# A change to a kernel

A Trainium2 kernel in raw Bass. Each change is traced through the code before it is run; then its result is given, and at the end why.

## The inputs

From the reference program:

~~~python
kernel_name = 'mk_flamingo_gated_d2_seqx_r4_74d05b'
~~~

The reference program's inputs, by name, type and shape:

~~~text
x: float32 [8, 256, 256]
ctx_512: float32 [8, 120, 128]
g_xattn: float32 [2]
g_ffn: float32 [2]
L0_xattn_Wq: float32 [256, 256]
L0_xattn_bq: float32 [256]
L0_xattn_Wk: float32 [128, 256]
L0_xattn_bk: float32 [256]
L0_xattn_Wv: float32 [128, 256]
L0_xattn_bv: float32 [256]
L0_ffn_gate_w: float32 [12, 256]
L0_ffn_expert_bias: float32 [12]
L0_ffn_w1: float32 [8, 512, 256]
L0_ffn_w2: float32 [8, 256, 512]
L1_xattn_Wq: float32 [256, 256]
L1_xattn_bq: float32 [256]
L1_xattn_Wk: float32 [128, 256]
L1_xattn_bk: float32 [256]
L1_xattn_Wv: float32 [128, 256]
L1_xattn_bv: float32 [256]
L1_xattn_Wo: float32 [256, 256]
L1_xattn_bo: float32 [256]
L1_ffn_weight: float32 [256, 256]
L1_ffn_bias: float32 [256]
~~~

## The kernel

This version passes the check below. Parts that the changes do not touch are left out, as marked.

~~~python
import itertools
from contextlib import ExitStack
import concourse.bass as bass
import numpy as np
from concourse import mybir
ALU = mybir.AluOpType
ACT = mybir.ActivationFunctionType
AX = mybir.AxisListType.X
F32, F32R, BF16, F16, I32 = (mybir.dt.float32, mybir.dt.float32r, mybir.dt.bfloat16, mybir.dt.float16,
                             mybir.dt.int32)
P = 128
B, S, D = 8, 256, 256
# ... lines 13 to 18 stand in the diff
WE = C * FF + FC * D
CHUNK = 512
CHUNKS = E_FFN * WE // CHUNK
LOADS = 8
PER_LOAD = CHUNKS // LOADS
BLOCKS = 2 * TILES + E_FFN - 1
PAIRS = (BLOCKS + 1) // 2
Y_ROWS, ZEROS = 1 + 2 * TILES * P + 2 * P, 4 * CHUNK
HEADS, DK = 16, 16
NB = 4
NX = 4
HG = HEADS // NB
EPS = 1e-5
GATES = 32
FP8_MAX = 448.0
EXPONENT, HALF_BIT, LEAST = 0x7F800000, 0x00400000, 1.5 * 2.0 ** 14
BLOCK_UP, HALF_BLOCK = 1.5 * 2.0 ** 23 * P, (P - 1) / 2
class Chain:
    def __init__(self, eng, sem, tick):
        self.eng, self.sem, self.tick, self.n, self.seen = eng, sem, tick, 0, 0
    def mark(self, ins):
        ins.then_inc(self.sem, 1)
        self.n = self.n + 1
        self.seen += 1
    def settle(self):
        self.eng.wait_ge(self.sem, self.n)
    def settle_apart(self):
        wait_apart(self.eng, self.sem, self.n, self.tick)
def wait(eng, sem, value):
    if not isinstance(value, int) or value > 0:
        eng.wait_ge(sem, value)
def wait_apart(eng, sem, value, tick):
    wait(eng, sem, value)
    if not isinstance(value, int):
        eng.sem_inc(tick, 1)
def cols(i, n):
    return slice(i * n, i * n + n) if isinstance(i, int) else bass.ds(i * n, n)
def build(nc, x, ctxT, wq0T, wk0, wv0, bq0, bk0, bv0, gateT, gbias, wmoe, wq1, wk1, wv1, wo1,
          bq1, bk1, bv1, bo1, wfT, bf, gains, c_ident, c_tri, c_count, c_token, c_head, out):
    ctx = ExitStack()
    with ctx:
        HB = B // 2 * LK
        def sb(name, shape, dt=F32, stack=ctx):
            return stack.enter_context(nc.sbuf_tensor(name, shape, dt))
        def sem(name):
# ... lines 64 to 72 stand in the diff
        gain = sb("gain", [P, 4])
        ones = sb("ones", [3, P])
# ... lines 75 to 80 stand in the diff
        blk_i = sb("blk_i", [P, PAIRS], I32)
# ... lines 82 to 86 left out
        stat1 = sb("stat1", [P, U, 6])
# ... lines 88 to 94 stand in the diff
        wo1_sb = sb("wo1_sb", [P, C, D])
# ... lines 96 to 119 left out
        wh = sb("wh", [P, E_FFN * WE], F32R, moe)
# ... lines 121 to 127 left out
        before = sb("before", [P, E_FFN, E_FFN], F32, con)
        token = sb("token", [P, 2 * TILES], F32, con)
        logit = sb("logit", [P, TILES * E_ALL], F32, con)
        att = ExitStack()
# ... lines 132 to 138 left out
        gbias_sb = sb("gbias_sb", [P, U * E_ALL], F32, att)
# ... lines 140 to 145 left out
        wsum = sb("wsum", [P, C], F32, att)
        wless = sb("wless", [P, C], F32, att)
        spread0 = sb("spread0", [P, 2, U, P], F32, att)
        lowest = sb("lowest", [P, 2, U], F32, att)
# ... lines 150 to 156 stand in the diff
        eq = sb("eq", V3, F32, rt)
        cand = sb("cand", V3, F32, rt)
        left = sb("left", V3, F32, rt)
        hot = sb("hot", [P, 2, TILES, E_ALL], F32, rt)
# ... lines 161 to 183 left out
        unused = sb("unused", [P, BLOCKS], F32, rt)
# ... lines 185 to 191 stand in the diff
        gate = sb("gate", [P, 2, FF], F32, ex_)
# ... lines 193 to 199 stand in the diff
        moe.close()
        xn_sb = sb("xn_sb", [P, TILES * D])
# ... lines 202 to 211 left out
        yg = sb("yg", [P, 2, 2, U, D])
        stat2 = sb("stat2", [P, U, 6])
# ... lines 214 to 216 left out
        rstd2 = sb("rstd2", [P, 2, U])
        stat3 = sb("stat3", [P, U, 6])
# ... lines 219 to 221 left out
        rstd3 = sb("rstd3", [P, 2, U])
        xq2 = sb("xq2", [P, 2, U, D])
# ... lines 224 to 246 left out
        zf = sb("zf", [P, 2, 2 * D], BF16)
        of = sb("of", [P, 4, 2 * D])
        def sems(names):
            return [sem(name) for name in names.split()]
        (ctx_in, x0_in, x_in, x_late_in, gate_in, con_in, wk_in, wq_in, wv_in, id_in, cst_in, wf_in, l1_in) = sems(
            "ctx_in x0_in x_in x_late_in gate_in con_in wk_in wq_in wv_in id_in cst_in wf_in l1_in")
        (set_up, gain_ok, act_tick, dve_tick, pool_tick, dve_own, pool_own) = sems(
            "set_up gain_ok act_tick dve_tick pool_tick dve_own pool_own")
        p1_mm, p1_act = sems("p1_mm p1_act")
        (merge_pe, merge_act, merge_dve, kq_done, kq_ok, v0_done, v0_ok) = sems(
            "merge_pe merge_act merge_dve kq_done kq_ok v0_done v0_ok")
        WKT, MERGED, BIASES, GATE_SUM = 1, 2, 3, 4
# ... lines 259 to 274 stand in the diff
         y_half, act_half, pe_half, dve_half, pool_half) = sems(
            "x2_ok st2_ok var2_ok rstd2_ok xn2_ok xt_done xt_ok q_done q_ok ql_ok kp_ok know_ok v_ok sel_ok "
            "s_done max_ok nmx_ok nt_done nmT_ok st_done e_ok pv_done2 vT_ok w_done o_ok ot_done oT_ok bo_ok bv_done wo_done "
            "x3_ok var3_ok rstd3_ok xn3_ok amax_ok vT_last xc3_last rowmax_ok "
            "y_half act_half pe_half dve_half pool_half")
        (red_ok, red_done, scale_ok, scale2_ok, one2_ok, sxn_ok, wf8_ok, ym_ok, yf_ok, yt_ok, y8_done, y8T_ok, acc_done,
         zf_ok, of_ok) = sems(
            "red_ok red_done scale_ok scale2_ok one2_ok sxn_ok wf8_ok ym_ok yf_ok yt_ok y8_done y8T_ok acc_done zf_ok "
            "of_ok")
        chunk_in = [sem(f"chunk_in{k}") for k in range(LOADS)]
        gathered = [sem(f"gathered{k}") for k in range(2)]
        y_stored = [sem(f"y_stored{k}") for k in range(2)]
        y_here = [sem(f"y_here{k}") for k in range(2)]
        stored = [sem(f"stored{k}") for k in range(4)]
        def ahead_of(i, k, n):
            return i + (k + n) // 2, (k + n) % 2
        def live(i, k, n):
            return not isinstance(i, int) or 0 <= 2 * i + k + n < BLOCKS
# ... lines 293 to 298 left out
        def projected(b):
# ... lines 300 to 305 stand in the diff
        def ring(n):
# ... lines 307 to 324 left out
        ROOTS0, ROOTS1 = ((0, 1), (1, 4), (4, 8)), ((0, 2), (2, 4), (4, 6), (6, 7), (7, 8))
        def root_of(b, roots):
            return 1 + next(k for k, (lo, hi) in enumerate(roots) if lo <= b < hi)
# ... lines 328 to 332 left out
        def gate_bank(b):
# ... lines 334 to 379 stand in the diff
                sp.wait_ge(y_stored[k], 16 * ((BLOCKS + 1 - k) // 2))
            y_b = y_d[1:1 + 2 * TILES * P, :].rearrange("(k b p u) n -> b p k (u n)", k=2, p=P, u=U)
            for u, sem_of in ((0, y_half), (1, y_here[0])):
                sp.dma_start(yg[:, 0, :, u, :], y_b[0][:, :, u * D:(u + 1) * D]).then_inc(sem_of, 16)
            for b in range(1, B):
                wait(sp, x2_ok, 2 * (b - 1))
                sp.dma_start(yg[:, b % 2].rearrange("p k u n -> p k (u n)"), y_b[b]).then_inc(y_here[b % 2], 16)
            out_b = out.rearrange("(b p u) n -> p b (u n)", p=P, u=U)
            for b in range(B):
                sp.wait_ge(of_ok, b + 1)
                sp.dma_start(out_b[:, b:b + 1, :], of[:, b % 4:b % 4 + 1, :]).then_inc(stored[b % 4], 16)
            for k in range(4):
                sp.wait_ge(stored[k], 16 * (B // 4))
        @block.gpsimd
        def _(pool):
            pool.dma_start(ident[:], c_ident).then_inc(id_in, 16)
            pool.dma_start(gains_sb[:], gains.partition_broadcast(P)).then_inc(cst_in, 16)
            pool.dma_start(tri[:], c_tri).then_inc(cst_in, 16)
            pool.dma_start(count[:], c_count).then_inc(cst_in, 16)
            pool.dma_start(token[:], c_token).then_inc(cst_in, 16)
            pool.dma_start(kmask[:], c_head).then_inc(cst_in, 16)
# ... lines 401 to 408 left out
            pool.memset(wh[:, E_FFN * WE - ZEROS:].bitcast(F32), 0.0).then_inc(set_up, 1)
            pool.wait_ge(set_up, 1)
            own = Chain(pool, pool_own, pool_tick)
            def root0(k):
                lo, hi = ROOTS0[k]
                pool.wait_ge(var0_ok, hi)
                own.mark(pool.tensor_tensor(rstd0[:, lo:hi, :], var0[:, lo:hi, :], half[:, 0:hi - lo, :], ALU.pow))
                own.settle()
                pool.tensor_tensor(std0[:, lo:hi, :], var0[:, lo:hi, :], rstd0[:, lo:hi, :], ALU.mult).then_inc(rstd0_ok, 1)
# ... lines 418 to 426 stand in the diff
                pool.tensor_tensor(wl[:, c], wl[:, c].bitcast(F32), wh[:, c], ALU.subtract).then_inc(split_l, 1)
# ... lines 428 to 453 left out
            root1(4)
# ... lines 455 to 461 stand in the diff
                pool.wait_ge(y_kept, n + 1)
                pool.indirect_dma_start(y_d, bass.IndirectOffsetOnAxis(ap=goal_i[:, n:n + 1], axis=0),
# ... lines 464 to 467 left out
            pool.wait_ge(zeroed, 16 * ZERO_LOADS)
# ... lines 469 to 513 left out
        def _(act):
# ... lines 515 to 529 left out
            def copy_keys(n):
# ... lines 531 to 535 left out
                nc.scalar.activation(kq[:, h * B // 2:(h + 1) * B // 2, cols(m, LK)],
                                     keys_bank(n).rearrange("p (b k) -> p b k", k=LK), ACT.Identity,
                                     bias=biases[:, k:k + 1]).then_inc(kq_ok, 1)
# ... lines 539 to 541 left out
            def spread_std(b):
                if b == 0:
                    act.wait_ge(id_in, 16)
                act.wait_ge(rstd0_ok, root_of(b, ROOTS0))
# ... lines 546 to 556 left out
            def copy_probT(b):
                act.wait_ge(probT_done, b + 1)
                wait(act, pv_done, b)
                nc.scalar.activation(probT[:], bank[0][0:LK, 0:S], ACT.Copy).then_inc(probT_copied, 1)
            def copy_xT1(b):
# ... lines 562 to 574 stand in the diff
                    act.wait_ge(scores_done, B)
                if j >= CHUNKS - ZEROS // CHUNK:
                    act.wait_ge(zeroed, 16 * ZERO_LOADS)
                c = cols(j, CHUNK)
                nc.scalar.activation(wh[:, c], wl[:, c].bitcast(F32), ACT.Copy).then_inc(split_h, 1)
# ... lines 580 to 627 left out
            spread_std(7)
# ... lines 629 to 635 stand in the diff
            exp0_of(6)
# ... lines 637 to 644 left out
            copy_probT(6)
# ... lines 646 to 660 stand in the diff
            nc.scalar.activation(rows_are[:], count[:].unsqueeze(2).to_broadcast([P, P, 2]), ACT.Copy, scale=-1.0)
            nc.scalar.activation(cols_are[:], count[:, 0:BLOCKS].unsqueeze(2).to_broadcast([P, BLOCKS, 2]), ACT.Copy,
                                 scale=float(P))
            for k in range(2):
# ... lines 665 to 673 stand in the diff
                act.wait_ge(p1_mm, n + 1)
                if what == "kt1":
                    half_of = kt1[:].rearrange("p (b c k) -> p b c k", b=B, c=C)[:, h * B // 2:(h + 1) * B // 2, m, :]
                    nc.scalar.activation(half_of,
                                         p1_bank(n)[:, 0:HB].rearrange("p (b k) -> p b k", k=LK), ACT.Identity,
                                         bias=bk1_sb[:, m:m + 1]).then_inc(p1_act, 1)
                else:
# ... lines 681 to 686 stand in the diff
                nc.scalar.activation(xh[:, k, :], bank[k][:, 0:D], ACT.Copy).then_inc(xh_ok, 1)
            def th_of(i, k):
                wait(act, h_done, 2 * i + k + 1)
                wait(act, gate_ok, 2 * i + k)
                nc.scalar.activation(th[:], bank[2 + k][:], ACT.Tanh, scale=0.5).then_inc(th_ok, 1)
            def gh_of(i, k):
                wait(act, g_done, 2 * i + k + 1)
                wait(act, y_done, 2 * i + k - 1)
                nc.scalar.activation(gh[:, k, :], bank[4 + k][:], ACT.Copy).then_inc(gh_ok, 1)
            def keep_y(i, k):
                wait(act, y_done, 2 * i + k + 1)
# ... lines 698 to 703 stand in the diff
                    th_of(*ahead_of(i, k, 3))
                if live(i, k, 0):
                    keep_y(i, k)
                if live(i, k, 2):
                    gh_of(*ahead_of(i, k, 2))
# ... lines 709 to 714 stand in the diff
                pair(i)
            for i in range(PAIRS - 3, PAIRS):
                pair(i)
            def norm2(b):
# ... lines 719 to 725 stand in the diff
                act.wait_ge(xt_done, b + 1)
                wait(act, q_done, b)
# ... lines 728 to 741 stand in the diff
                nc.scalar.activation(xT2[:, :, rows(u)], bank[u].rearrange("p (c s) -> p c s", c=C)[:, :, rows(u)],
                                     ACT.Copy).then_inc(out_sem, 1)
            def copy_q_half(u, n, q_sem, out_sem):
                act.wait_ge(q_sem, n)
                for m in range(C):
                    ins = nc.scalar.activation(qh[:, 0, m, rows(u)], bank[u][:, m * S + u * P:m * S + u * P + P], ACT.Identity,
                                               bias=bq1_sb[:, m:m + 1])
# ... lines 749 to 756 left out
            def copy_q(b):
                act.wait_ge(q_done, b + 1)
                wait(act, st_done, 2 * (b - 1))
                for m in range(C):
                    ins = nc.scalar.activation(qh[:, b % 2, m, :], bank[1][:, m * S:(m + 1) * S], ACT.Identity,
                                               bias=bq1_sb[:, m:m + 1])
                ins.then_inc(q_ok, 1)
            def copy_max(b):
                act.wait_ge(nt_done, b + 1)
                wait(act, st_done, 2 * b)
                nc.scalar.activation(nmT[:], bank[0][:, 0:S], ACT.Copy).then_inc(nmT_ok, 1)
# ... lines 768 to 779 left out
            def copy_last_oT(r):
                act.wait_ge(ot_done, 2 * (B - 1) + r + 1)
                act.wait_ge(wo_done, B - 1)
                nc.scalar.activation(oT[:, r, :], outputs(B - 1, r)[:, r * S:(r + 1) * S], ACT.Copy).then_inc(oT_ok, 1)
# ... lines 784 to 797 stand in the diff
                act.wait_ge(xc3_last, U)
                act.wait_ge(rowmax_ok, 1)
                for u in range(U):
                    t = cols(2 * (B - 1) + u, D)
                    ins = nc.scalar.activation(xn_sb[:, t], xn_sb[:, t], ACT.Copy, scale=rstd3[:, (B - 1) % 2, u:u + 1])
                ins.then_inc(xn3_ok, 1)
            act.wait_ge(l1_in, 16 * 4)
# ... lines 805 to 843 left out
            def scaled_up(b):
# ... lines 845 to 847 left out
                nc.scalar.activation(ym[:, b % 4, :], xn_sb[:, cols(b, U * D)], ACT.Abs,
                                     scale=red[:, 12:13]).then_inc(ym_ok, 1)
# ... lines 850 to 883 left out
        @block.vector
# ... lines 885 to 891 stand in the diff
                own.mark(ins)
                own.settle()
                for u in range(U):
                    ins = dve.bn_aggr(mean_t[:, b, u, 0:2], stat_t[:, u, :])
# ... lines 896 to 902 stand in the diff
                dve.wait_ge(wq_in, 32)
                own.mark(dve.tensor_reduce(wsum[:], wq0_sb[:], AX, ALU.add))
                own.settle()
                own.mark(dve.tensor_scalar(wless[:], wsum[:], -1.0 / D, None, ALU.mult))
# ... lines 907 to 914 left out
            def scale_value_bias():
                dve.wait_ge(wv_in, 32)
# ... lines 917 to 919 left out
            def centre_gate():
                dve.wait_ge(merge_pe, GATE_SUM)
                dve.scalar_tensor_tensor(gate_sb[:, :, 0:E_ALL],
                                         bank[4][:, 0:E_ALL].unsqueeze(1).to_broadcast([P, C, E_ALL]), 2.0 / D, gate_sb[:, :, 0:E_ALL], ALU.mult, ALU.add).then_inc(merge_dve, 1)
# ... lines 924 to 943 left out
            def stats1(b):
# ... lines 945 to 947 left out
                dve.tensor_reduce(var1[:, b, :], mean1[:, b, :, 1:3], AX, ALU.add).then_inc(var1_ok, 1)
            def copy_xT1(b):
                dve.wait_ge(xT1_done, b + 1)
                wait(dve, logit_done, b - 1)
                dve.tensor_copy(xT1[:, b % 2, :], bank[4][:]).then_inc(xT1_copied, 1)
            def low(j):
                dve.wait_ge(split_h, j + 1)
                c = cols(j, CHUNK)
                dve.tensor_tensor(wl[:, c], wl[:, c].bitcast(F32), wh[:, c], ALU.subtract).then_inc(split_d, 1)
            def logits_of(b):
                if b == 0:
                    dve.wait_ge(gate_in, 32)
                dve.wait_ge(logit_done, b + 1)
# ... lines 961 to 967 stand in the diff
                own.mark(ins)
                own.settle()
# ... lines 970 to 1080 left out
            then(dve.tensor_tensor(tokcol[:], onecol[:], by_two(token16[:], TILES, BLOCKS), ALU.mult))
            for n in range(4):
# ... lines 1083 to 1090 stand in the diff
            dve.wait_ge(slots_done, 1)
# ... lines 1092 to 1107 left out
            dve.wait_ge(wf_in, 16)
# ... lines 1109 to 1111 left out
            def weights():
# ... lines 1113 to 1117 left out
                then(dve.tensor_scalar(cw[:], wval[:].rearrange("p k t -> p (k t)"), gain[:, 1:2], 0.5, ALU.mult, ALU.mult))
# ... lines 1119 to 1124 stand in the diff
                then(dve.reciprocal(red[:, 5:6], red[:, 3:4]))
                then(dve.tensor_scalar(red[:, 7:8], red[:, 5:6], FP8_MAX, FP8_MAX, ALU.mult, ALU.min))
                then(dve.reciprocal(red[:, 9:10], red[:, 7:8]))
            def xl_of(i, k):
                wait(dve, xh_ok, 2 * i + k + 1)
                dve.tensor_tensor(xl[:, k, :], bank[k][:, 0:D], xh[:, k, :], ALU.subtract).then_inc(xl_ok, 1)
            def gate_of(i, k):
                wait(dve, th_ok, 2 * i + k + 1)
                wait(dve, g_done, 2 * i + k - 1)
                dve.scalar_tensor_tensor(gate[:, k, :], th[:], 1.0, bank[2 + k][:], ALU.add, ALU.mult).then_inc(gate_ok, 1)
            def gl_of(i, k):
                wait(dve, gh_ok, 2 * i + k + 1)
                dve.tensor_tensor(gl[:, k, :], bank[4 + k][:], gh[:, k, :], ALU.subtract).then_inc(gl_ok, 1)
# ... lines 1138 to 1146 left out
                slot(i, 1)
# ... lines 1148 to 1159 stand in the diff
            weights()
# ... lines 1161 to 1165 left out
                pair(i)
# ... lines 1167 to 1186 stand in the diff
                then(ins)
                dve.tensor_scalar(less_t, mean_t[:, :, 0], -1.0, None, ALU.mult)
                dve.tensor_scalar(var_t, mean_t[:, :, 1], EPS, None, ALU.add).then_inc(out_sem, 1)
            def spread2(b):
                dve.wait_ge(st2_ok, 2 * b + 2)
                wait(dve, xn2_ok, b - 1)
                spread(stat2, mean2[:, b % 2], var2[:, b % 2, :], less2[:, b % 2, :], var2_ok)
            def spread_half(u, out_sem):
                dve.wait_ge(st2_ok, u + 1)
# ... lines 1196 to 1222 left out
            def divide(b, r):
# ... lines 1224 to 1226 left out
                then(dve.reciprocal(rsum2[:, r, :], at[:, :, DK]))
# ... lines 1228 to 1255 stand in the diff
                dve.wait_ge(xn3_ok, b + 1)
                dve.tensor_reduce(amx[:, b:b + 1], xn_sb[:, cols(b, U * D)], AX, ALU.max,
# ... lines 1258 to 1266 left out
            dve.wait_ge(l1_in, 16 * 4)
            dve.wait_ge(y_done, BLOCKS)
# ... lines 1269 to 1364 left out
            def push(b):
                dve.wait_ge(yf_ok, b + 1)
                wait(dve, y8_done, b - 1)
                dve.scalar_tensor_tensor(yt[:, b % 2, :], xn_sb[:, cols(b, U * D)], red[:, 6:7], ym[:, b % 4, :], ALU.mult,
                                         ALU.add).then_inc(yt_ok, 1)
# ... lines 1370 to 1376 stand in the diff
            dve.scalar_tensor_tensor(sxn[0:3, :], sxh[:].bitcast(F32), ident[0:3, 2:3], sxp[:], ALU.mult,
# ... lines 1378 to 1404 left out
        def _(pe):
            def transpose_wk():
                pe.wait_ge(id_in, 16)
                pe.wait_ge(wk_in, 32)
                for c in range(C):
                    ins = pe.transpose(bank[0][:, c * P:(c + 1) * P], wk0_sb[:, c * P:(c + 1) * P], ident[:])
                ins.then_inc(merge_pe, 1)
# ... lines 1412 to 1422 stand in the diff
                pe.wait_ge(ctx_in, 16)
# ... lines 1424 to 1499 left out
            def transpose_x1(b):
                if b == 0:
                    pe.wait_ge(merge_dve, GATE_CENTRED)
                pe.wait_ge(x1_done, b + 1)
# ... lines 1504 to 1510 stand in the diff
                if b == 0:
# ... lines 1512 to 1514 left out
                pe.wait_ge(xT1_copied, b + 1)
                wait(pe, logit_kept, b if b < B - 3 else b - 1)
# ... lines 1517 to 1520 left out
                ins.then_inc(logit_done, 1)
            def products1(lo, hi):
                for n, (what, m, h) in list(enumerate(P1))[lo:hi]:
                    wait(pe, p1_act, n - 3)
                    if n == 0:
                        pe.wait_ge(con_in, IN_CON)
# ... lines 1527 to 1531 left out
                    elif n == 3:
                        pe.wait_ge(logit_kept, B)
# ... lines 1534 to 1647 left out
            def wait_y(i, k):
                wait(pe, gl_ok, 2 * i + k + 1)
                wait(pe, y_kept, 2 * i + k - 1)
            def y_part(k, e, n):
# ... lines 1652 to 1656 left out
                if n == 3 * FC - 1:
                    ins.then_inc(y_done, 1)
            def wait_h(i, k):
                wait(pe, xl_ok, 2 * i + k + 1)
                wait(pe, gate_ok, 2 * i + k - 1)
            def h_part(k, e, n):
                c, part = n // 3, n % 3
                ins = pe.matmul(bank[2 + k][:], (xl if part == 2 else xh)[:, k, c * P:(c + 1) * P],
                                (wl if part == 1 else wh)[:, bass.ds(e + c * FF, FF)], start=n == 0, stop=n == 3 * C - 1)
# ... lines 1666 to 1675 stand in the diff
                wait(pe, gate_ok, 2 * i + k + 1)
                wait(pe, gl_ok, 2 * i + k - 1)
            def g_part(k, c):
                ins = pe.transpose(bank[4 + k][:, c * P:(c + 1) * P], gate[:, k, c * P:(c + 1) * P], ident[:])
                if c == FC - 1:
                    ins.then_inc(g_done, 1)
            def mix(i, k, e_y, e_h):
# ... lines 1683 to 1688 left out
                if h:
                    wait_h(hi, hk)
# ... lines 1691 to 2019 left out
~~~

## The check

Each version is built for the chip and then run in the instruction-level simulator with its race detector on. The run must end, and the outputs must be finite and agree with the reference within bounds. A version can fail by a data race, a semaphore race, a deadlock, NaN or inf, wrong values, a read of memory that it has not written, or a refusal by the build. The simulator fills memory that was never written with NaN and refuses most reads of bytes that still belong to an earlier tile.

## Change 1, to the kernel above

~~~diff
--- before.py
+++ after.py
@@ -13,6 +13,7 @@
 LK = 120
 U = S // P
 TILES = B * U
+XP = D + 2
 C = D // P
 E_ALL, E_FFN, FF = 12, 8, 512
 FC = FF // P
@@ -64,9 +65,9 @@
             return ctx.enter_context(nc.semaphore(name))
         two = [ctx.enter_context(nc.psum_tensor(f"two{i}", [P, 1024], F32)) for i in range(4)]
         bank = [two[i // 2][:, i % 2 * 512:i % 2 * 512 + 512] for i in range(8)]
-        xn_d = nc.dram_tensor("xn_d", [1 + B * S, D], F32).ap()
+        xn_d = nc.dram_tensor("xn_d", [1 + B * S, XP], F32).ap()
         y_d = nc.dram_tensor("y_d", [Y_ROWS, D], F32).ap()
-        x_sb = sb("x_sb", [P, TILES * D])
+        x_sb = sb("x_sb", [P, TILES * XP])
         ident = sb("ident", [P, P])
         less_ident = sb("less_ident", [P, P], BF16)
         gains_sb = sb("gains_sb", [P, 4])
@@ -75,6 +76,8 @@
         half = sb("half", [P, B // 2, U])
         cw = sb("cw", [P, 2 * TILES])
         cz = sb("cz", [P, TILES])
+        keep_x = sb("keep_x", [P, TILES])
+        add_x = sb("add_x", [P, TILES])
         unit = sb("unit", [P, 2])
         slot_i = sb("slot_i", [P, BLOCKS], I32)
         goal_i = sb("goal_i", [P, BLOCKS], I32)
@@ -88,7 +91,6 @@
         mean1 = sb("mean1", [P, B, U, 3])
         less1 = sb("less1", [P, B, U])
         var1 = sb("var1", [P, B, U])
-        rstd1 = sb("rstd1", [P, B, U])
         bk1_sb = sb("bk1_sb", [P, C])
         bv1_sb = sb("bv1_sb", [P, C])
         kmask = sb("kmask", [P, 2])
@@ -150,7 +152,6 @@
         prob = sb("prob", [P, 2, U * LK], F32, att)
         probT = sb("probT", [LK, S], F32, att)
         xT1 = sb("xT1", [P, 2, C * S], F32, att)
-        xq1 = sb("xq1", [P, NX, U * D], F32, att)
         att.close()
         rt = ExitStack()
         V3 = [P, TILES, E_ALL]
@@ -185,7 +186,8 @@
         rt.close()
         con.close()
         ex_ = ExitStack()
-        xg = sb("xg", [P, 2, D], F32, ex_)
+        xg = sb("xg", [P, 2, XP], F32, ex_)
+        xq = sb("xq", [P, 2, D], F32, ex_)
         xh = sb("xh", [P, 2, D], F32R, ex_)
         xl = sb("xl", [P, 2, D], F32R, ex_)
         th = sb("th", [P, FF], F32, ex_)
@@ -193,7 +195,6 @@
         gh = sb("gh", [P, 2, FF], F32R, ex_)
         gl = sb("gl", [P, 2, FF], F32R, ex_)
         y_sb = sb("y_sb", [P, 2, D], F32, ex_)
-        xz = sb("xz", [P, U * D], F32, ex_)
         wfm = sb("wfm", [P, C * D], F32, ex_)
         wfe = sb("wfe", [P, C * D], I32, ex_)
         ex_.close()
@@ -259,16 +260,16 @@
         WKT_KEPT, MERGED_KEPT = 1, 2
         WQ_CENTRED, BIASES_KEPT, GATE_CENTRED = 1, 2, 3
         (xT_done, xT_copied, spread_ok, scores_done, max_done, exp_done, probT_done, probT_copied, pv_done, x1_done,
-         xq1_ready, xT1_done, xT1_copied, logit_done, logit_kept, var0_ok, rstd0_ok, var1_ok, rstd1_ok) = sems(
+         xT1_done, xT1_copied, logit_done, logit_kept, var0_ok, rstd0_ok, var1_ok, rstd1_ok) = sems(
             "xT_done xT_copied spread_ok scores_done max_done exp_done probT_done probT_copied pv_done x1_done "
-            "xq1_ready xT1_done xT1_copied logit_done logit_kept var0_ok rstd0_ok var1_ok rstd1_ok")
-        xn_stored = [sem(f"xn_stored{k}") for k in range(NX)]
+            "xT1_done xT1_copied logit_done logit_kept var0_ok rstd0_ok var1_ok rstd1_ok")
+        xn_stored = sem("xn_stored")
         split_h, split_l, split_d = sems("split_h split_l split_d")
         (pairs_ok, rank_done, dif_ok, ex_ok, onerow_ok, onerow_used, slots_done, slots_kept, blocks_kept, goals_kept, iota_ok, zeroed) = sems(
             "pairs_ok rank_done dif_ok ex_ok onerow_ok onerow_used slots_done slots_kept blocks_kept goals_kept iota_ok "
             "zeroed")
-        (xz_in, xz_used, xgT_done, xh_ok, xl_ok, h_done, th_ok, gate_ok, g_done, gh_ok, gl_ok, y_done, y_kept) = sems(
-            "xz_in xz_used xgT_done xh_ok xl_ok h_done th_ok gate_ok g_done gh_ok gl_ok y_done y_kept")
+        (xq_ok, xgT_done, xh_ok, xl_ok, h_done, th_ok, gate_ok, g_done, gh_ok, gl_ok, y_done, y_kept) = sems(
+            "xq_ok xgT_done xh_ok xl_ok h_done th_ok gate_ok g_done gh_ok gl_ok y_done y_kept")
         (x2_ok, st2_ok, var2_ok, rstd2_ok, xn2_ok, xt_done, xt_ok, q_done, q_ok, ql_ok, kp_ok, know_ok, v_ok,
          sel_ok, s_done, max_ok, nmx_ok, nt_done, nmT_ok, st_done, e_ok, pv_done2, vT_ok, w_done, o_ok, ot_done, oT_ok,
          bo_ok, bv_done, wo_done, x3_ok, var3_ok, rstd3_ok, xn3_ok, amax_ok, vT_last, xc3_last, rowmax_ok,
@@ -300,6 +301,15 @@
             return bank[1] if b == B - 2 else bank[0]
         def last_rows(u):
             return bank[7 - 6 * u][:, 0:D]
+        x3 = x_sb[:].rearrange("p (t n) -> p t n", n=XP)
+        def x_tile(t):
+            return x_sb[:, t * XP:t * XP + D] if isinstance(t, int) else x_sb[:, bass.ds(t * XP, D)]
+        def x_batch(b):
+            return x3[:, U * b:U * b + U, 0:D]
+        def x_rstd(t):
+            return x_sb[:, t * XP + D:t * XP + D + 1]
+        def pair_of(ap):
+            return ap.rearrange("p (u n) -> p u n", u=U)
         BOTH, FIRST, SECOND = slice(0, 2), slice(0, 1), slice(1, 2)
         def rows(u):
             return slice(u * P, u * P + P)
@@ -334,46 +344,42 @@
             return bank[6 if b in (B - 3, B - 1) else 5][:, 0:U * GATES]
         @block.sync
         def _(sp):
-            xv = x.rearrange("(b p u) n -> p b (u n)", p=P, u=U)
-            x4 = x_sb[:].rearrange("p (b n) -> p b n", b=B)
+            xv = x.rearrange("(b p u) n -> p b u n", p=P, u=U)
+            x4 = x_sb[:].rearrange("p (b u n) -> p b u n", b=B, u=U)[:, :, :, 0:D]
             sp.dma_start(ctxT_sb[:], ctxT).then_inc(ctx_in, 16)
-            sp.dma_start(x4[:, 0:1, :], xv[:, 0:1, :]).then_inc(x0_in, 16)
+            sp.dma_start(x4[:, 0], xv[:, 0]).then_inc(x0_in, 16)
             sp.wait_ge(wq_in, 32)
-            sp.dma_start(x4[:, 1:4, :], xv[:, 1:4, :]).then_inc(x_in, 16)
+            for b in range(1, 4):
+                sp.dma_start(x4[:, b], xv[:, b]).then_inc(x_in, 16)
             sp.dma_start(gate_sb[:, :, 0:E_ALL], gateT).then_inc(gate_in, 16)
             sp.dma_start(gbias_sb[:], gbias.partition_broadcast(P)).then_inc(gate_in, 16)
             late = [(wk1_sb[:], wk1), (wv1_sb[:], wv1), (bk1_sb[:], bk1)]
             for m in range(LOADS):
                 if m == LOADS - 2:
                     sp.wait_ge(set_up, 2)
-                    sp.dma_start(xn_d[0:1, :], wh[0:1, E_FFN * WE - D:].bitcast(F32)).then_inc(zeroed, 16)
+                    sp.dma_start(xn_d[0:1, :], wh[0:1, E_FFN * WE - XP:].bitcast(F32)).then_inc(zeroed, 16)
                     y_p = y_d[1:1 + 2 * TILES * P, :].rearrange("(p r) n -> p (r n)", p=P)
                     for c in range(0, 2 * TILES * D, ZEROS):
                         sp.dma_start(y_p[:, c:c + ZEROS], wh[:, E_FFN * WE - ZEROS:].bitcast(F32)).then_inc(zeroed, 16)
                 c = cols(m, PER_LOAD * CHUNK)
                 sp.dma_start(wl[:, c].bitcast(F32), wmoe[:, c]).then_inc(chunk_in[m], 16)
                 if m == 0:
-                    sp.dma_start(x4[:, 4:B, :], xv[:, 4:B, :]).then_inc(x_late_in, 16)
+                    for b in range(4, B):
+                        sp.dma_start(x4[:, b], xv[:, b]).then_inc(x_late_in, 16)
                     for dst, src in late:
                         sp.dma_start(dst, src).then_inc(con_in, 16)
                     sp.dma_start(bv1_sb[:], bv1.rearrange("o (c p) -> p (o c)", p=P),
                                  allow_slow_non_contiguous=True).then_inc(con_in, 16)
             sp.dma_start(wf_sb[:], wfT).then_inc(wf_in, 16)
             for b in range(B):
-                sp.wait_ge(xq1_ready, b + 1)
+                sp.wait_ge(rstd1_ok, root_of(b, ROOTS1))
                 sp.dma_start(xn_d[1:, :].rearrange("(b p u) n -> b p (u n)", p=P, u=U)[b],
-                             xq1[:, b % NX, :]).then_inc(xn_stored[b % NX], 16)
-            for k in range(NX):
-                sp.wait_ge(xn_stored[k], 16 * (B // NX))
+                             x_sb[:, cols(b, U * XP)]).then_inc(xn_stored, 16)
+            sp.wait_ge(xn_stored, 16 * B)
             sp.wait_ge(pv_done, B)
             for dst, src in ((wq1_sb, wq1), (bq1_sb, bq1), (wo1_sb, wo1)):
                 sp.dma_start(dst[:], src).then_inc(l1_in, 16)
             sp.dma_start(bo1_sb[:], bo1.partition_broadcast(2)).then_inc(l1_in, 16)
-            xn_b = xn_d[1:, :].rearrange("(b p u) n -> b p (u n)", p=P, u=U)
-            sp.wait_ge(y_kept, 1)
-            for b in range(B):
-                wait(sp, xz_used, b)
-                sp.dma_start(xz[:], xn_b[b]).then_inc(xz_in, 16)
             sp.wait_ge(y_done, BLOCKS)
             sp.dma_start(bf_sb[:], bf.partition_broadcast(3)).then_inc(wf_in, 16)
             for k in range(2):
@@ -418,9 +424,11 @@
             def root1(k):
                 lo, hi = ROOTS1[k]
                 pool.wait_ge(var1_ok, hi)
-                own.mark(pool.tensor_tensor(rstd1[:, lo:hi, :], var1[:, lo:hi, :], half[:, 0:hi - lo, :], ALU.pow))
+                t, n = slice(U * lo, U * hi), U * (hi - lo)
+                rstd, less = x3[:, t, D], x3[:, t, D + 1]
+                own.mark(pool.tensor_tensor(rstd, var1[:].rearrange("p b u -> p (b u)")[:, t], half[:].rearrange("p b u -> p (b u)")[:, 0:n], ALU.pow))
                 own.settle()
-                pool.tensor_tensor(less1[:, lo:hi, :], less1[:, lo:hi, :], rstd1[:, lo:hi, :], ALU.mult).then_inc(rstd1_ok, 1)
+                pool.tensor_tensor(less, less1[:].rearrange("p b u -> p (b u)")[:, t], rstd, ALU.mult).then_inc(rstd1_ok, 1)
             def low(j):
                 pool.wait_ge(split_h, j + 1)
                 c = cols(j, CHUNK)
@@ -455,7 +463,7 @@
             low(31)
             pool.wait_ge(slots_kept, 1)
             def gather(n):
-                wait(pool, xgT_done, n - 1)
+                wait(pool, xq_ok, n - 1)
                 pool.indirect_dma_start(xg[:, n % 2, :], None, xn_d, bass.IndirectOffsetOnAxis(
                     ap=slot_i[:, n:n + 1], axis=0)).then_inc(gathered[n % 2], 16)
             def scatter(n):
@@ -562,13 +570,6 @@
                 act.wait_ge(xT1_done, b + 1)
                 wait(act, logit_done, b - 1)
                 nc.scalar.activation(xT1[:, b % 2, :], bank[4][:], ACT.Copy).then_inc(xT1_copied, 1)
-            def norm1(b):
-                act.wait_ge(rstd1_ok, root_of(b, ROOTS1))
-                wait(act, xn_stored[b % NX], 16 * (b // NX))
-                for u in range(U):
-                    ins = nc.scalar.activation(xq1[:, b % NX, u * D:(u + 1) * D], x_sb[:, cols(2 * b + u, D)], ACT.Identity,
-                                               scale=rstd1[:, b, u:u + 1], bias=less1[:, b, u:u + 1])
-                ins.then_inc(xq1_ready, 1)
             def high(j):
                 act.wait_ge(chunk_in[j // PER_LOAD], 16)
                 if (j + 1) * CHUNK > XT:
@@ -629,7 +630,6 @@
             copy_probT(3)
             for j in range(18, 20):
                 high(j)
-            norm1(0)
             for j in range(20, 22):
                 high(j)
             copy_probT(4)
@@ -646,15 +646,11 @@
             for j in range(27, 29):
                 high(j)
             copy_xT1(4)
-            norm1(1)
-            norm1(2)
             copy_probT(7)
             high(29)
             copy_xT1(5)
-            norm1(3)
             high(30)
             copy_xT1(6)
-            norm1(4)
             copy_xT1(7)
             high(31)
             nc.scalar.activation(less_ident[:], ident[:], ACT.Copy, scale=-1.0)
@@ -665,9 +661,6 @@
                 ins = nc.scalar.activation(token16[:, cols(k, TILES // 2), :].rearrange("p t k -> p (t k)"),
                                            token[:, cols(k, TILES)], ACT.Identity, scale=1.0 - 2 * k, bias=unit[:, k:k + 1])
             ins.then_inc(iota_ok, 1)
-            norm1(5)
-            norm1(6)
-            norm1(7)
             act.wait_ge(con_in, IN_CON)
             act.wait_ge(pv_done, B)
             for n, (what, m, h) in enumerate(P1):
@@ -681,6 +674,11 @@
                     nc.scalar.activation(v1[:, m * D:(m + 1) * D], p1_bank(n)[0:LK, 0:D], ACT.Copy).then_inc(p1_act, 1)
             act.wait_ge(dif_ok, 1)
             nc.scalar.activation(ex[:], dif[:], ACT.Exp).then_inc(ex_ok, 1)
+            def norm_of(i, k):
+                act.wait_ge(gathered[k], 16 * (i + 1))
+                wait(act, xgT_done, 2 * i + k - 1)
+                nc.scalar.activation(xq[:, k, :], xg[:, k, 0:D], ACT.Identity, scale=xg[:, k, D:D + 1],
+                                     bias=xg[:, k, D + 1:D + 2]).then_inc(xq_ok, 1)
             def xh_of(i, k):
                 wait(act, xgT_done, 2 * i + k + 1)
                 wait(act, h_done, 2 * i + k - 1)
@@ -698,6 +696,8 @@
                 wait(act, y_stored[k], 16 * i)
                 nc.scalar.activation(y_sb[:, k, :], bank[6 + k][:, 0:D], ACT.Copy).then_inc(y_kept, 1)
             def slot(i, k):
+                if live(i, k, 5):
+                    norm_of(*ahead_of(i, k, 5))
                 if live(i, k, 4):
                     xh_of(*ahead_of(i, k, 4))
                 if live(i, k, 3):
@@ -709,6 +709,7 @@
             def pair(i):
                 slot(i, 0)
                 slot(i, 1)
+            norm_of(0, 0)
             for i in range(-2, 1):
                 pair(i)
             with act.Fori(1, PAIRS - 3) as i:
@@ -719,7 +720,7 @@
                 act.wait_ge(rstd2_ok, b + 1)
                 wait(act, xt_done, b - 1)
                 for u in range(U):
-                    ins = nc.scalar.activation(xq2[:, b % 2, u, :], x_sb[:, cols(2 * b + u, D)], ACT.Identity,
+                    ins = nc.scalar.activation(xq2[:, b % 2, u, :], x_tile(2 * b + u), ACT.Identity,
                                                scale=rstd2[:, b % 2, u:u + 1], bias=less2[:, b % 2, u:u + 1])
                 ins.then_inc(xn2_ok, 1)
             def copy_xT2(b):
@@ -728,14 +729,14 @@
                 nc.scalar.activation(xT2[:].rearrange("p c s -> p (c s)"), bank[0][:], ACT.Copy).then_inc(xt_ok, 1)
             def norm_first_half():
                 act.wait_ge(dve_half, 1)
-                nc.scalar.activation(xq2[:, 0, 0, :], x_sb[:, cols(0, D)], ACT.Identity,
+                nc.scalar.activation(xq2[:, 0, 0, :], x_tile(0), ACT.Identity,
                                      bias=less2[:, 0, 0:1]).then_inc(act_half, 1)
                 act.wait_ge(pool_half, 1)
                 act.wait_ge(act_half, 1)
                 nc.scalar.activation(xq2[:, 0, 0, :], xq2[:, 0, 0, :], ACT.Copy, scale=rstd2[:, 0, 0:1]).then_inc(act_half, 1)
             def norm_second_half():
                 act.wait_ge(rstd2_ok, 1)
-                nc.scalar.activation(xq2[:, 0, 1, :], x_sb[:, cols(1, D)], ACT.Identity, scale=rstd2[:, 0, 1:2],
+                nc.scalar.activation(xq2[:, 0, 1, :], x_tile(1), ACT.Identity, scale=rstd2[:, 0, 1:2],
                                      bias=less2[:, 0, 1:2]).then_inc(xn2_ok, 1)
             def copy_xT_half(u, n, xt_sem, out_sem):
                 act.wait_ge(xt_sem, n)
@@ -784,14 +785,13 @@
             def norm3(b):
                 act.wait_ge(rstd3_ok, b + 1)
                 for u in range(U):
-                    t = cols(2 * b + u, D)
-                    ins = nc.scalar.activation(xn_sb[:, t], x_sb[:, t], ACT.Identity, scale=rstd3[:, b % 2, u:u + 1],
+                    ins = nc.scalar.activation(xn_sb[:, cols(2 * b + u, D)], x_tile(2 * b + u), ACT.Identity, scale=rstd3[:, b % 2, u:u + 1],
                                                bias=less3[:, b % 2, u:u + 1])
                 ins.then_inc(xn3_ok, 1)
             def centre_last():
                 act.wait_ge(var3_ok, B)
                 for u in range(U):
-                    nc.scalar.activation(xn_sb[:, cols(2 * (B - 1) + u, D)], x_sb[:, cols(2 * (B - 1) + u, D)], ACT.Identity,
+                    nc.scalar.activation(xn_sb[:, cols(2 * (B - 1) + u, D)], x_tile(2 * (B - 1) + u), ACT.Identity,
                                          bias=less3[:, (B - 1) % 2, u:u + 1]).then_inc(xc3_last, 1)
             def scale_last():
                 act.wait_ge(rstd3_ok, B)
@@ -885,7 +885,7 @@
         def _(dve):
             own = Chain(dve, dve_own, dve_tick)
             def tile_of(b, u):
-                return x_sb[:, cols(2 * b + u, D)]
+                return x_tile(2 * b + u)
             def spreads(b, stat_t, mean_t):
                 for u in range(U):
                     ins = dve.bn_stats(stat_t[:, u, :], tile_of(b, u))
@@ -896,7 +896,7 @@
                 own.mark(ins)
                 own.settle()
             def stats0(b):
-                dve.wait_ge(x0_in if b == 0 else x_in if b < 4 else x_late_in, 16)
+                dve.wait_ge(x0_in if b == 0 else x_in if b < 4 else x_late_in, 16 if b == 0 else 16 * ((b - 1) % 4 + 1) if b < 4 else 16 * (b - 3))
                 spreads(b, stat0, mean0)
                 dve.tensor_reduce(var0[:, b, :], mean0[:, b, :, 1:3], AX, ALU.add).then_inc(var0_ok, 1)
             def sum_queries():
@@ -961,7 +961,7 @@
                 dve.wait_ge(rstd1_ok, root_of(b, ROOTS1))
                 for u in range(U):
                     ins = dve.scalar_tensor_tensor(logit[:, cols(2 * b + u, E_ALL)], gate_bank(b)[:, u * GATES:u * GATES + E_ALL],
-                                                   rstd1[:, b, u:u + 1], gbias_sb[:, cols(u, E_ALL)], ALU.mult, ALU.add)
+                                                   x_rstd(2 * b + u), gbias_sb[:, cols(u, E_ALL)], ALU.mult, ALU.add)
                 ins.then_inc(logit_kept, 1)
             dve.wait_ge(set_up, 1)
             def then(ins):
@@ -1083,8 +1083,7 @@
                 wait(dve, onerow_used, n - 1)
                 dve.tensor_tensor(onerow[:, n % 2], rows_are[:].unsqueeze(1).to_broadcast([P, 4, P, 2]),
                                   by_two(row[:, 4 * n:4 * n + 4], 4, P), ALU.is_equal).then_inc(onerow_ok, 1)
-            for k in range(NX):
-                dve.wait_ge(xn_stored[k], 16 * (B // NX))
+            dve.wait_ge(xn_stored, 16 * B)
             dve.tensor_scalar(spare[:], token[:, 0:2], 2.0 * TILES * P + 1.0, None, ALU.add)
             then(dve.scalar_tensor_tensor(cmp[:], over(first[:, 1:E_FFN], BLOCKS + 4), 1.0 / P,
                                           wide(count[:, 0:BLOCKS + 4], E_FFN - 1), ALU.mult, ALU.is_le))
@@ -1119,6 +1118,9 @@
                 then(dve.tensor_tensor(wgt[:], wgt[:], wval[:], ALU.subtract))
                 then(dve.tensor_tensor(cz[:], wgt[:, 0, :], wgt[:, 1, :], ALU.add))
                 then(dve.tensor_scalar(cz[:], cz[:], gain[:, 1:2], None, ALU.mult))
+                dve.tensor_tensor(add_x[:], cz[:], x3[:, :, D + 1], ALU.mult)
+                then(dve.tensor_tensor(keep_x[:], cz[:], x3[:, :, D], ALU.mult))
+                then(dve.tensor_scalar(keep_x[:], keep_x[:], 1.0, None, ALU.add))
             def scale_of_wf():
                 own.settle()
                 then(dve.tensor_scalar(red[:, 3:4], red[:, 3:4], 1e-12, None, ALU.max))
@@ -1148,12 +1150,8 @@
             def pair_xz(i):
                 for k in range(2):
                     slot(i, k)
-                    if k == 0:
-                        wait_apart(dve, xz_in, 16 * i, dve_tick)
                     t = 2 * i + (k - 2)
-                    ins = dve.scalar_tensor_tensor(x_sb[:, cols(t, D)], xz[:, k * D:(k + 1) * D], cz[:, cols(t, 1)],
-                                                   x_sb[:, cols(t, D)], ALU.mult, ALU.add)
-                ins.then_inc(xz_used, 1)
+                    dve.tensor_scalar(x_tile(t), x_tile(t), keep_x[:, cols(t, 1)], add_x[:, cols(t, 1)], ALU.mult, ALU.add)
             slot(-2, 0)
             scale_of_wf()
             slot(-2, 1)
@@ -1167,20 +1165,20 @@
             for i in range(PAIRS - 3, PAIRS):
                 pair(i)
             def combine(b, u):
-                t = cols(2 * b + u, D)
+                t = x_tile(2 * b + u)
                 if (b, u) == (0, 0):
                     dve.wait_ge(y_half, 16)
                 else:
                     dve.wait_ge(y_here[b % 2], 16 * (b // 2 + 1))
                 for k in range(2):
-                    ins = dve.scalar_tensor_tensor(x_sb[:, t], yg[:, b % 2, k, u, :],
-                                                   cw[:, cols((2 * b + u) + k * TILES, 1)], x_sb[:, t], ALU.mult, ALU.add)
+                    ins = dve.scalar_tensor_tensor(t, yg[:, b % 2, k, u, :], cw[:, cols((2 * b + u) + k * TILES, 1)], t,
+                                                   ALU.mult, ALU.add)
                     if k == 0:
                         then(ins)
                 ins.then_inc(x2_ok, 1)
             def stats2(b, u):
                 dve.wait_ge(x2_ok, 2 * b + u + 1)
-                dve.bn_stats(stat2[:, u, :], x_sb[:, cols(2 * b + u, D)]).then_inc(st2_ok, 1)
+                dve.bn_stats(stat2[:, u, :], x_tile(2 * b + u)).then_inc(st2_ok, 1)
             def spread(stat_t, mean_t, var_t, less_t, out_sem):
                 for u in range(U):
                     ins = dve.bn_aggr(mean_t[:, u, :], stat_t[:, u, :])
@@ -1228,28 +1226,26 @@
                 dve.tensor_tensor(att_o[:, r].rearrange("p u (h d) -> p (u h) d", d=DK), at[:, :, 0:DK],
                                   wide(rsum2[:, r, :], DK), ALU.mult).then_inc(o_ok, 1)
             def add_attention(b):
-                t = cols(b, U * D)
                 dve.wait_ge(wo_done, b + 1)
                 dve.wait_ge(xn2_ok, b + 1)
-                dve.scalar_tensor_tensor(x_sb[:, t], projected(b), gain[:, 2:3], x_sb[:, t], ALU.mult,
+                dve.scalar_tensor_tensor(x_batch(b), pair_of(projected(b)), gain[:, 2:3], x_batch(b), ALU.mult,
                                          ALU.add).then_inc(x3_ok, 1)
             def add_last():
                 dve.wait_ge(xn2_ok, B)
                 dve.wait_ge(xn3_ok, B - 2)
                 for u in range(U):
-                    t = cols(2 * (B - 1) + u, D)
+                    t = x_tile(2 * (B - 1) + u)
                     dve.wait_ge(wo_done, B + u)
-                    dve.scalar_tensor_tensor(x_sb[:, t], last_rows(u), gain[:, 2:3], x_sb[:, t], ALU.mult,
-                                             ALU.add).then_inc(x3_ok, 1)
+                    dve.scalar_tensor_tensor(t, last_rows(u), gain[:, 2:3], t, ALU.mult, ALU.add).then_inc(x3_ok, 1)
                 for u in range(U):
                     dve.wait_ge(x3_ok, B + u)
-                    ins = dve.bn_stats(stat3[:, u, :], x_sb[:, cols(2 * (B - 1) + u, D)])
+                    ins = dve.bn_stats(stat3[:, u, :], x_tile(2 * (B - 1) + u))
                 then(ins)
             def spread3(b):
                 dve.wait_ge(x3_ok, b + 1)
                 wait(dve, xn3_ok, b - 1)
                 for u in range(U):
-                    ins = dve.bn_stats(stat3[:, u, :], x_sb[:, cols(2 * b + u, D)])
+                    ins = dve.bn_stats(stat3[:, u, :], x_tile(2 * b + u))
                 then(ins)
                 spread(stat3, mean3[:, b % 2], var3[:, b % 2, :], less3[:, b % 2, :], var3_ok)
             def largest_of(b):
@@ -1370,7 +1366,7 @@
             def add_ffn(b):
                 dve.wait_ge(zf_ok, b + 1)
                 wait(dve, stored[b % 4], 16 * (b // 4))
-                dve.scalar_tensor_tensor(of[:, b % 4, :], zf[:, b % 2, :], gain[:, 3:4], x_sb[:, cols(b, U * D)],
+                dve.scalar_tensor_tensor(pair_of(of[:, b % 4, :]), pair_of(zf[:, b % 2, :]), gain[:, 3:4], x_batch(b),
                                          ALU.mult, ALU.add).then_inc(of_ok, 1)
             then(dve.tensor_scalar(sxp[:], ones[:], red[0:3, 6:7], None, ALU.mult))
             then(dve.tensor_copy(sxh[:], sxp[:]))
@@ -1412,11 +1408,11 @@
             def transpose_x0(b):
                 if b == 0:
                     pe.wait_ge(id_in, 16)
-                pe.wait_ge(x0_in if b == 0 else x_in if b < 4 else x_late_in, 16)
+                pe.wait_ge(x0_in if b == 0 else x_in if b < 4 else x_late_in, 16 if b == 0 else 16 * ((b - 1) % 4 + 1) if b < 4 else 16 * (b - 3))
                 wait(pe, xT_copied, b)
                 for c in range(C):
                     for u in range(U):
-                        k = (2 * b + u) * D + c * P
+                        k = (2 * b + u) * XP + c * P
                         ins = pe.transpose(bank[5][:, c * S + u * P:c * S + u * P + P], x_sb[:, k:k + P], ident[:])
                 ins.then_inc(xT_done, 1)
             def warm(n):
@@ -1504,7 +1500,7 @@
                 wait(pe, xT1_copied, b)
                 for c in range(C):
                     for u in range(U):
-                        k = (2 * b + u) * D + c * P
+                        k = (2 * b + u) * XP + c * P
                         ins = pe.transpose(bank[4][:, c * S + u * P:c * S + u * P + P], x_sb[:, k:k + P], ident[:])
                 ins.then_inc(xT1_done, 1)
             def gate_of(b):
@@ -1666,10 +1662,10 @@
                 if n == 3 * C - 1:
                     ins.then_inc(h_done, 1)
             def wait_x(i, k):
-                wait(pe, gathered[k], 16 * (i + 1))
+                wait(pe, xq_ok, 2 * i + k + 1)
                 wait(pe, xl_ok, 2 * i + k - 1)
             def x_part(k, c):
-                ins = pe.transpose(bank[k][:, c * P:(c + 1) * P], xg[:, k, c * P:(c + 1) * P], ident[:])
+                ins = pe.transpose(bank[k][:, c * P:(c + 1) * P], xq[:, k, c * P:(c + 1) * P], ident[:])
                 if c == C - 1:
                     ins.then_inc(xgT_done, 1)
             def wait_g(i, k):
~~~

### Trace

Step 1. Hunks in order.
- `XP = D + 2` = 258. `xn_d` and `x_sb` get rows of 258 words. `keep_x` and `add_x` are new; `rstd1`, `xq1` and `xz` go; `xg` widens; `xq` is new.
- Semaphores `xq1_ready`, `xz_in`, `xz_used` and the four `xn_stored` go; one `xn_stored` and `xq_ok` come.
- Helpers `x3`, `x_tile`, `x_batch`, `x_rstd`, `pair_of`.
- sync: x loads split into one DMA per batch on `x_in` and `x_late_in`; zero row is XP wide; `xn_d` is stored straight from `x_sb` after `rstd1_ok`; the xz reload goes.
- Pool: `root1` writes columns D and D+1 of `x_sb`; `gather` waits on `xq_ok`.
- Activation: `norm1` goes, `norm_of` comes (slot lead 5); norm2 and norm3 are re-addressed.
- Vector: `stats0` waits, logit scalar, `xn_stored` wait, `keep_x`/`add_x`, `pair_xz`, and re-addressing in combine, attention and output.
- PE: `transpose_x0` waits, stride XP, `wait_x` and `x_part` on `xq`.

Step 2. Layout. Tile t starts at t*258, and its 256 x values end before column D. `x_sb[:, cols(b, U*XP)]` is 516 words and matches two 258-word rows of `xn_d` for (p, u). Gathers fill `xg[:, k, :]` with 258 words from rows of 258. The zero row takes 258 words from the tail of `wh`, inside the 2048 zeroed words. The shapes close. `x_sb` and the two new buffers grow 256 bytes in all, `xq1` frees 8 KiB from its stack, and `xz` (2048 bytes) makes way for `xq` (2048). No space question follows.

Step 3. Are the pad columns written before they are read? `root1` takes k = 0: lo, hi = 0, 2, so t = 0..3, n = 4, and `half` flattened has 8 words. rstd is marked and settled, then `less` carries `rstd1_ok`. ROOTS1 covers batches 0..7, hence tiles 0..15. The store waits `rstd1_ok` at `root_of(b, ROOTS1)`: 1,1,2,2,3,3,4,5. Only one Pool stream increments it. The x values in the store come before `var1_ok`, through stats1. Both pads are on the page before the store, and logits read `x_rstd` under the same wait.

Step 4. Does anything overwrite `x_sb` while the store reads it? The first later writer is `pair_xz` on Vector, well after `dve.wait_ge(xn_stored, 16 * B)`. Eight stores give 128, and the wait is for 128, the full total. This shared semaphore is unambiguous because only the total is waited for.

Step 5. The split input loads. The old code had one DMA of batches 1..3 on `x_in` and one of 4..7 on `x_late_in`, each with a wait of 16 (the full total). Now `for b in range(1, 4): sp.dma_start(x4[:, b], xv[:, b]).then_inc(x_in, 16)` issues three with no wait between them. The consumers wait `16 * ((b - 1) % 4 + 1)`: b = 1 gives 16, b = 2 gives 32, b = 3 gives 48. For the late ones, `16 * (b - 3)` gives 16, 32, 48, 64 over four DMAs in flight.
Can 16 be reached without batch 1's data? Each DMA posts up to 16 separate +1 increments from its engines. The Trainium skill's page "DMA: Bandwidth & Descriptors" says completion is not FIFO per issuing engine, and that two in-flight DMAs sharing one semaphore let a wait pass before the earlier has landed. With 128 partitions k = 16, so batch 2's early engines can fill batch 1's count. The wait of 16 at `stats0(1)` and at `transpose_x0(1)` can be met by increments of different DMAs.

Step 6. Does some other line order these loads? Before them stands `sp.wait_ge(wq_in, 32)`, which precedes all three. Between them stands nothing; between the four late ones, nothing. The consumer's own order does not hold the issuer back. Elsewhere the kernel avoids this: `chunk_in` has one semaphore per load, and in `y_here[b % 2]` the load of b waits `x2_ok` of the earlier use. The full waits (48 for b = 3, 64 for b = 7) are sound; 16 and 32 on `x_in` and 16, 32, 48 on `x_late_in` are not.

Step 7. Expert loop handshake. `norm_of` reads `xg[k]` after `gathered[k] >= 16(i+1)`, and the next gather into that slot waits `xq_ok >= n-1`, i.e. block n-2 normalised. For n = 2 that is 1. Each gather parity therefore has one DMA in flight, so this semaphore keeps one meaning. `xq[k]` is reused after `xgT_done >= 2i+k-1`; block 2 waits 1, block 0 transposed. PE waits `xq_ok >= 2i+k+1`. The counts fit.

Step 8. Prologue: `norm_of(0, 0)`, then slot(-2,0) gives live 1 and `norm_of(0, 1)`, then `xh_of` for block 0. Last: live stops at BLOCKS. Activation now needs gather n+5 before `keep_y(n)`, where it formerly needed n+4 through `xh_of`. Whether Pool issues gather n+5 before its scatter n lies in lines left out, so this stays open and carries no verdict.

Step 9. Vector arithmetic. The old value x + cz*(x*rstd + less) equals x*(1 + cz*rstd) + cz*less. `keep_x` = cz*rstd + 1 and `add_x` = cz*less agree with it. The chain settles after `keep_x`; `add_x` is issued earlier on the same FIFO engine than the marked ops. Tiles 2i-2 and 2i-1 match the old indices. [P,1] fp32 pointer scalars are legal on Vector, and the two share a dtype.

Step 10. Ranking. The partial waits on `x_in` are met near the start of the kernel, with batch 1's statistics and transpose, and they are ambiguous on every schedule in the sense a detector checks: nothing orders the increments. The underlying stale read of `x_sb` is the same fault seen as data, but it shows through the semaphore's count first. The possible gather-lead stall would come far later. The forecast is a semaphore race on `x_in` (or `x_late_in`).

Verdict before the run: it fails with a semaphore race (chance of passing: 10 in 100).

### Result

The version failed with a semaphore race.

~~~text
SemaphoreRace: PE (I-2696) waits for semaphore $102 x_in >= 16, which can be met by SP (I-55) (incremented it to 16) and also by SP (I-57) (incremented it to 48): on hardware the wait may pass after either.
~~~

## Trying a fix

Steps 5 and 6 found it. The message's PE (I-2696) is `transpose_x0(1)` waiting for `x_in >= 16`; SP (I-55) and SP (I-57) are two of the three loads on `x_in`. One repair is full totals, 48 on `x_in` and 64 on `x_late_in`, in `transpose_x0` and `stats0` alike.

~~~diff
--- before.py
+++ after.py
@@ -897,5 +897,5 @@
                 own.settle()
             def stats0(b):
-                dve.wait_ge(x0_in if b == 0 else x_in if b < 4 else x_late_in, 16 if b == 0 else 16 * ((b - 1) % 4 + 1) if b < 4 else 16 * (b - 3))
+                dve.wait_ge(x0_in if b == 0 else x_in if b < 4 else x_late_in, 16 if b == 0 else 16 * 3 if b < 4 else 16 * (B - 4))
                 spreads(b, stat0, mean0)
                 dve.tensor_reduce(var0[:, b, :], mean0[:, b, :, 1:3], AX, ALU.add).then_inc(var0_ok, 1)
@@ -1409,5 +1409,5 @@
                 if b == 0:
                     pe.wait_ge(id_in, 16)
-                pe.wait_ge(x0_in if b == 0 else x_in if b < 4 else x_late_in, 16 if b == 0 else 16 * ((b - 1) % 4 + 1) if b < 4 else 16 * (b - 3))
+                pe.wait_ge(x0_in if b == 0 else x_in if b < 4 else x_late_in, 16 if b == 0 else 16 * 3 if b < 4 else 16 * (B - 4))
                 wait(pe, xT_copied, b)
                 for c in range(C):
~~~

Three loads give exactly 48 and four give exactly 64, so each wait now needs every increment of its group, as the old grouped loads did. SP issues each group without waiting on PE or Vector in between, so the later release adds no cycle. Space is unchanged. The main risk is a hidden second fault: `norm_of` needs gather n+5 before `keep_y(n)`, and Pool's order is in left-out lines. A pass is still more likely than not. Chance of passing: 77 in 100.

The patched version passed the check.

The run confirms that full totals clear the reported race and that no second fault shows in the simulator; the patched version was not run on a chip. The fault is cured with more order than needed: batch 1 waits for batches 2 and 3, and batch 4 for 5 to 7, so the change's release of each batch by itself is given up. The late waits were mended in the same patch, and no run tested them alone.

## Why change 1 failed

The deciding rule comes from the Trainium skill's page "DMA: Bandwidth & Descriptors": a DMA's engines finish independently and each posts its own +1, so with several DMAs in flight on one semaphore and no wait between them, a count short of their total does not show that a particular one of them has landed. Before the change one DMA carried batches 1 to 3 and another 4 to 7, so 16 was each semaphore's full total.

A chip could be harmed too: the same page reports stale partitions on trn2 from this pattern in one test program, so batch 1 could be transposed or measured before it has landed.

The trace in hindsight. The forecast before the run was right, by the true cause. Step 5 decided it, and step 6 confirmed that no line stands between the loads; both hold. Recounted: three loads total 48, four late loads 64, eight stores 128.

Step 8 rested on left-out lines about Pool's order of gathers and scatters. The patched version keeps that slot lead and ends, so the order does not deadlock in the simulator. It also keeps the single `xn_stored` with its wait for the full 128, the pad columns and the `keep_x` arithmetic, and the check raises nothing against what steps 3, 4, 7 and 9 say of them.

To carry over. When one DMA is split into several on the same semaphore, check each reader's wait: a count short of the total of everything that can be in flight is not safe. A reader of one piece can wait for that total, as here. To be released by its piece alone, it needs that piece's own semaphore, or the next load must be issued only after the earlier load's full count has arrived or after the reader's wait has passed.
